# A change to a kernel

A Trainium2 kernel in Tile for eight cores. Each change is traced through the code before it is run; then its result is given, and at the end why.

## The inputs

From the reference program:

~~~python
kernel_name = 'mk_sandwich_d1_jaxref_r4_d56d23'
~~~

The reference program's inputs, by name, type and shape, before any split over the cores:

~~~text
L0_attn_x: bfloat16 [4, 1024, 512]
L0_attn_Wq: bfloat16 [512, 512]
L0_attn_Wk: bfloat16 [512, 128]
L0_attn_Wv: bfloat16 [512, 128]
L0_attn_Wo: bfloat16 [512, 512]
L0_ffn_gate_w: bfloat16 [64, 512]
L0_ffn_gate_up_proj: bfloat16 [64, 512, 384]
L0_ffn_down_proj: bfloat16 [64, 192, 512]
L0_ffn_shared_gate_w: bfloat16 [384, 512]
L0_ffn_shared_up_w: bfloat16 [384, 512]
L0_ffn_shared_down_w: bfloat16 [512, 384]
~~~

## The kernel

This version passes the check below. Parts that the changes do not touch are left out, as marked.

~~~python
import numpy as np
import concourse.bass as bass
import concourse.tile as tile
from concourse import mybir
from concourse.kernels.custom_comms.mesh import tile_mesh_allgather_device, tile_mesh_alltoall_device
G = [list(range(8))]
W8 = ("core_a", "core_b", "hbm")
BF = mybir.dt.bfloat16
F32 = mybir.dt.float32
I32 = mybir.dt.int32
U32 = mybir.dt.uint32
ALU = mybir.AluOpType
ACTF = mybir.ActivationFunctionType
AX = mybir.AxisListType
NB, S, D, E, CAP, I_, SI = 4, 1024, 512, 64, 128, 192, 384
T = NB * S
MAX_SUM = 1.0e20
EPS = 1e-5
def input_shard_spec():
    return {
        "L0_attn_x": (None, W8, None),
        "L0_attn_Wq": (None, W8),
        "L0_attn_Wk": (None, W8),
        "L0_attn_Wv": (None, W8),
        "L0_ffn_gate_up_proj": (W8, None, None),
        "L0_ffn_down_proj": (W8, None, None),
    }
def _tables():
    import ml_dtypes
    bf = ml_dtypes.bfloat16
    inv = 1.0 / 10000.0 ** (np.arange(8, dtype=np.float32) / 8)
    fr = np.outer(np.arange(S, dtype=np.float32), inv)
    c, s = np.cos(fr), np.sin(fr)
    rope = np.zeros((128, S), np.float32)
    for h in range(4):
        for d in range(16):
            rope[32 * h + d] = c[:, d // 2]
            rope[32 * h + 16 + d] = (-1.0 if d % 2 == 0 else 1.0) * s[:, d // 2]
    ident = np.eye(128, dtype=np.float32)
    tri = (np.arange(128)[:, None] <= np.arange(128)[None, :]).astype(np.float32)
    rep = np.zeros((128, 128), np.float32)
    for r in list(range(32)) + list(range(64, 96)):
        for cc in range(128):
            rep[r, cc] = 1.0 if r % 16 == cc % 16 else 0.0
    selb = np.zeros((128, 8, 128), np.float32)
    for e in range(8):
        for a in range(16):
            for b in range(8):
                selb[e * 16 + a, b, 8 * a + b] = 1.0
    diag = np.zeros((128, 8, 8), np.float32)
    for e in range(8):
        diag[e * 16:(e + 1) * 16, e, :] = 1.0
    iota16 = np.tile(np.arange(16, dtype=np.float32)[None], (128, 1))
    hsel = (np.arange(128)[:, None] // 32 == np.arange(4)[None, :]).astype(np.float32)
    lt8 = np.tile((np.arange(8)[None, :] < np.arange(8)[:, None]).astype(np.float32).reshape(1, 64), (128, 1))
    neg = (tri - 1.0) * 65536.0
    big = np.concatenate([ident, tri, rep, hsel, neg, selb.reshape(128, -1), diag.reshape(128, -1), iota16, lt8], 1).astype(bf)
    small = np.zeros((128, 40), np.float32)
    small[:, 0] = np.arange(128)
    small[:, 1] = T + 128 + np.arange(128)
    small[:, 8:40] = (np.arange(32) + 1)[None]
    return rope.astype(bf), big, small
def kernel(tc: tile.TileContext, ins: dict, outs: list) -> None:
    nc = tc.nc
    x, wq, wk, wv = (ins["L0_attn_" + k] for k in ("x", "Wq", "Wk", "Wv"))
    wo = ins["L0_attn_Wo"]
    gw, gup, dwn = ins["L0_ffn_gate_w"], ins["L0_ffn_gate_up_proj"], ins["L0_ffn_down_proj"]
    sg, su, sd = ins["L0_ffn_shared_gate_w"], ins["L0_ffn_shared_up_w"], ins["L0_ffn_shared_down_w"]
    rope_np, big_np, small_np = _tables()
    rope_d = nc.inline_tensor(rope_np, name="rope_tab")
    big_d = nc.inline_tensor(big_np, name="big_tab")
    small_d = nc.inline_tensor(small_np, name="small_tab")
    with (
        tc.sbuf_pool(name="const", bufs=1) as cp,
        tc.sbuf_pool(name="work", bufs=2) as wp,
        tc.sbuf_pool(name="ptile", bufs=5) as pp,
        tc.psum_pool(name="psS", bufs=2) as psS,
        tc.psum_pool(name="psA", bufs=1) as psA,
        tc.psum_pool(name="psM", bufs=3) as psM,
        tc.tile_pool(name="dram", bufs=1, space=bass.MemoryType.DRAM) as dp,
    ):
        xs = cp.tile([128, NB, D], BF, name="xs")
        xv = x[:, :, :].rearrange("b p d -> p b d")
        nc.sync.dma_start(out=xs[:, 0, :], in_=xv[:, 0, :])
        NCB = big_np.shape[1]
        big = cp.tile([128, NCB], BF, name="big")
        nc.scalar.dma_start(out=big[:, 0:516], in_=big_d[:, 0:516])
        wqs = cp.tile([128, 4, 64], BF, name="wqs")
        nc.scalar.dma_start(out=wqs[:], in_=wq[:, :].rearrange("(k p) c -> p k c", p=128))
        for b in range(1, NB):
            nc.sync.dma_start(out=xs[:, b, :], in_=xv[:, b, :])
        ident, tri, rep = big[:, 0:128], big[:, 128:256], big[:, 256:384]
        hsel = big[:, 384:388]
# ... lines 94 to 98 left out
        wks = cp.tile([128, 4, 16], BF, name="wks")
        nc.scalar.dma_start(out=wks[:], in_=wk[:, :].rearrange("(k p) c -> p k c", p=128))
        wb = cp.tile([128, 4, 64], BF, name="wb")
        nc.scalar.dma_start(out=wb[:, :, 32:48], in_=wv[:, :].rearrange("(k p) c -> p k c", p=128))
        rope = cp.tile([128, S], BF, name="rope")
        nc.scalar.dma_start(out=rope[:], in_=rope_d[:, :])
        ropk = cp.tile([128, 512], BF, name="ropk")
        for n in range(2):
            nc.scalar.dma_start(out=ropk[64 * n:64 * n + 32, :], in_=rope_d[0:32, 512 * n:512 * n + 512])
        mhalf = cp.tile([128, 4], F32, name="mhalf")
# ... lines 109 to 111 left out
        wa = cp.tile([128, 4, 4, 32], BF, name="wa")
# ... lines 113 to 121 left out
        xtab = dp.tile([T + 128, D], BF, name="xtab")
        ptab = dp.tile([T + 128, D], BF, name="ptab")
        xtab3 = dp.tile([T + 128, D], BF, name="xtab3")
        ptab3 = dp.tile([T + 128, D], BF, name="ptab3")
        def misc(shape, dt):
            return psM.tile(shape, dt, name="m", tag="m")
        def rstd(var, name):
            r = wp.tile([128, 1], F32, name=name)
            ve = wp.tile([128, 1], F32, name=name + "e")
            nc.vector.tensor_scalar(ve[:], var, EPS, None, ALU.add)
            nc.gpsimd.tensor_tensor(r[:], ve[:], mhalf[:, 0:1], ALU.pow)
            return r
        def lnstats(src, name):
            st = wp.tile([128, 6], F32, name=name + "s")
            nc.vector.bn_stats(st[:], src)
            mv = wp.tile([128, 2], F32, name=name + "mv")
            nc.vector.bn_aggr(mv[:], st[:])
            return mv, rstd(mv[:, 1:2], name + "r")
        def transpose4(src, name, bufs=2):
            ps = misc([128, 4, 128], BF)
            for k in range(4):
                nc.tensor.transpose(ps[:, k, :], src[:, 128 * k:128 * k + 128], ident)
            o = wp.tile([128, 4, 128], BF, name=name, bufs=bufs)
            nc.vector.tensor_copy(o[:], ps[:])
            return o
        state = [dict() for _ in range(NB)]
        mv0 = cp.tile([128, NB, 2], F32, name="mv0")
        r0 = cp.tile([128, NB], F32, name="r0")
        ve0 = cp.tile([128, NB], F32, name="ve0")
        xTs = []
        for grp in ((0,), (1, 2, 3)):
            lo, hi = grp[0], grp[-1] + 1
            for b in grp:
                st6 = wp.tile([128, 6], F32, name="st6")
# ... lines 156 to 159 left out
            for b in grp:
                xn = wp.tile([128, D], BF, name="xn", tag="xn2")
                nc.vector.tensor_scalar(xn[:], xs[:, b, :], mv0[:, b, 0:1], r0[:, b:b + 1], ALU.subtract, ALU.mult)
                xTs.append(transpose4(xn, "xT", bufs=4))
        for b in range(NB):
            xall = wp.tile([128, 8, 512], BF, name="xall", tag="b8", bufs=5)
            tile_mesh_allgather_device(tc, xall[:], xTs[b][:].rearrange("p k t -> p (k t)"),
                                       "R p f -> S p R f", replica_groups=G)
            state[b]["xall"] = xall
        xl = state[3]["xall"]
        small = cp.tile([128, 40], F32, name="small")
        wos = cp.tile([128, 4, D], BF, name="wos")
        gws = cp.tile([64, D], BF, name="gws")
        sgs = [pp.tile([128, D], BF, name=f"sg{c}", tag="xg", bufs=10) for c in range(3)]
        sus = [pp.tile([128, D], BF, name=f"su{c}", tag="xg", bufs=10) for c in range(3)]
        sds = [pp.tile([128, SI], BF, name=f"sd{c}", tag="xg", bufs=10) for c in range(4)]
        gus = cp.tile([128, 8, 4, SI], BF, name="gus")
        dns = cp.tile([96, 8, 2, D], BF, name="dns")
        zer = cp.tile([128, 1, D], BF, name="zer")
        ones = cp.tile([128, 128], BF, name="ones")
        nc.gpsimd.memset(ones[:], 1.0)
        nc.gpsimd.memset(zer[:], 0.0)
        vps = []
        for b in range(NB):
            vp = cp.tile([128, 8, 32], BF, name=f"vp{b}")
# ... lines 185 to 187 left out
        sentinel = dp.tile([128, 2], BF, name="sentinel")
        hold = nc.sync.dma_start(out=sentinel[:, :], in_=xl[:, 7, 0:2])
        with tc.issue_after(hold.ins):
            nc.sync.dma_start(out=big[:, 516:NCB], in_=big_d[:, 516:NCB])
            nc.sync.dma_start(out=small[:], in_=small_d[:, :])
            nc.sync.dma_start(out=gws[:], in_=gw[:, :])
            for k in range(4):
                nc.sync.dma_start(out=wos[:, k], in_=wo[128 * k:128 * k + 128, :])
            for c in range(3):
                nc.sync.dma_start(out=sgs[c][:], in_=sg[128 * c:128 * c + 128, :])
                nc.sync.dma_start(out=sus[c][:], in_=su[128 * c:128 * c + 128, :])
            for c in range(4):
                nc.sync.dma_start(out=sds[c][:], in_=sd[128 * c:128 * c + 128, :])
            for e in range(8):
                for k in range(4):
                    nc.sync.dma_start(out=gus[:, e, k], in_=gup[e, 128 * k:128 * k + 128, :])
                for k in range(2):
                    nc.sync.dma_start(out=dns[:, e, k], in_=dwn[e, 96 * k:96 * k + 96, :])
            nc.sync.dma_start(out=xtab[T:T + 128, :], in_=zer[:, 0, :])
            for i in range(12):
                nc.sync.dma_start(out=ptab[256 * i:256 * (i + 1), :].rearrange("(k p) d -> p k d", p=128),
                                  in_=zer[:].to_broadcast([128, 2, D]))
            nc.sync.dma_start(out=ptab[T:T + 128, :], in_=zer[:, 0, :])
            nc.sync.dma_start(out=xtab3[T:T + 128, :], in_=zer[:, 0, :])
            for i in range(12, 16):
                nc.sync.dma_start(out=ptab3[256 * i:256 * (i + 1), :].rearrange("(k p) d -> p k d", p=128),
                                  in_=zer[:].to_broadcast([128, 2, D]))
            nc.sync.dma_start(out=ptab3[T:T + 128, :], in_=zer[:, 0, :])
        sgT = cp.tile([128, 4, SI], BF, name="sgT")
        suT = cp.tile([128, 4, SI], BF, name="suT")
        sdT = cp.tile([128, 3, D], BF, name="sdT")
        gwT = cp.tile([128, 4, E], BF, name="gwT")
        def wT_gate():
            ps = misc([128, 4, 64], BF)
            for k in range(4):
                nc.tensor.transpose(ps[:, k, :], gws[:, 128 * k:128 * k + 128], ident[0:64, 0:64])
            nc.vector.tensor_copy(gwT[:], ps[:])
        def wT_up(src, dst, k):
            ps = misc([128, 3, 128], BF)
            for c in range(3):
                nc.tensor.transpose(ps[:, c, :], src[c][:, 128 * k:128 * k + 128], ident)
            nc.vector.tensor_copy(dst[:, k, :], ps[:].rearrange("p c t -> p (c t)"))
        def wT_down(k):
            ps = misc([128, 4, 128], BF)
            for c in range(4):
                nc.tensor.transpose(ps[:, c, :], sds[c][:, 128 * k:128 * k + 128], ident)
            nc.vector.tensor_copy(sdT[:, k, :], ps[:].rearrange("p c t -> p (c t)"))
        def qkv_units(b):
            st = state[b]
            st["qp"] = wp.tile([128, S], BF, name="qp")
            st["kb"] = wp.tile([128, 512], BF, name="kb")
            st["kp"] = wp.tile([128, S], BF, name="kp")
            half = {}
            def kv(hf):
                xa = st["xall"][:].rearrange("p r (k t) -> p k r t", k=4)
                if hf == 0:
                    half["k"] = misc([128, 512], F32)
                pb = half["k"]
                for k in (2 * hf, 2 * hf + 1):
                    for n in range(2):
                        nc.tensor.matmul(pb[64 * n:64 * n + 64, :].rearrange("p (r t) -> p r t", r=4), wb[:, k, :],
                                         xa[:, k, 4 * n:4 * n + 4, :], start=(k == 0), stop=(k == 3),
                                         skip_group_check=True)
                if hf:
                    nc.vector.tensor_tensor(st["kb"][:], pb[:], ropk[:], ALU.mult)
            def q(n, hf):
                xa = st["xall"][:].rearrange("p r (k t) -> p k r t", k=4)
                sl = slice(512 * n, 512 * n + 512)
                if hf == 0:
                    half["q"] = misc([128, 512], F32)
                ps = half["q"]
                for k in (2 * hf, 2 * hf + 1):
                    nc.tensor.matmul(ps[:].rearrange("p (r t) -> p r t", r=4), wa[:, k].rearrange("p h d -> p (h d)"),
                                     xa[:, k, 4 * n:4 * n + 4, :], start=(k == 0), stop=(k == 3))
                if hf:
                    nc.vector.tensor_tensor(st["qp"][:, sl], ps[:], rope[:, sl], ALU.mult)
            def krep(n):
                sl = slice(512 * n, 512 * n + 512)
                pk = misc([128, 512], F32)
                nc.tensor.matmul(pk[:], rep[64 * n:64 * n + 32, :], st["kb"][64 * n:64 * n + 32, :], start=True, stop=True)
                nc.vector.tensor_copy(st["kp"][:, sl], pk[:])
            def vrow(n):
                pv = misc([128, 4, 16], F32)
                for j in range(4):
                    rows = slice(64 * n + 32, 64 * n + 48)
                    nc.tensor.matmul(pv[:, j, :], st["kb"][rows, 128 * j:128 * j + 128], ident[rows, rows],
                                     start=True, stop=True)
                nc.vector.tensor_copy(vps[b][:, 4 * n:4 * n + 4, 0:16], pv[:])
# ... lines 276 to 278 left out
            for n in range(2):
                for hf in range(2):
                    units.append((0, .43, .6 * hf, lambda n=n, hf=hf: q(n, hf)))
                units += [(0, .22, .6, lambda n=n: krep(n)), (0, .22, .13, lambda n=n: vrow(n))]
            return units
        steps = []
        for b in range(NB):
            for J in range(2):
                js = [0, 1, 2, 3] if J == 0 else [4, 0, 5, 1, 6, 2, 7, 3]
                for n, j in enumerate(js):
                    steps.append((b, J, j, n == 0, n == len(js) - 1))
        accs = {}
        def s_exp(b, J, j, first, last, warm):
# ... lines 292 to 295 left out
            for hp in range(2):
                sp = psS.tile([128, 2, 512], F32, name="sp", tag="sp")
# ... lines 298 to 310 left out
                pt = pp.tile([128, 2, 512], BF, name="pt", bufs=5)
                nc.scalar.activation(pt[:, :, qo:512], sp[:, :, qo:512], ACTF.Exp, scale=0.25)
                pts.append(pt)
            return pts, qo
        def pv_step(b, J, j, first, last, pts, qo):
            if first:
                accs[(b, J)] = psA.tile([128, 512], F32, name="acc", tag="acc")
            acc = accs[(b, J)]
            for h in range(4):
                nc.tensor.matmul(acc[32 * h:32 * h + 32, qo:512], vps[b][:, j, :], pts[h // 2][:, h % 2, qo:512],
                                 start=first, stop=last, skip_group_check=True)
            if last:
                asb = wp.tile([128, 512], BF, name="asb")
                nc.vector.tensor_copy(asb[:], acc[:])
                state[b]["asb"] = asb
        def exact_attention(b):
# ... lines 327 to 329 left out
            with tc.If(fl > 0):
                sc = wp.tile([128, 2, 1024], F32, name="sc", tag="b8", bufs=5)
                pb = wp.tile([128, 4, 1024], BF, name="pb", tag="b8", bufs=5)
                ssb, kcol = sc[:, 0], sc[:, 1]
                prob, pT, bias = pb[:, 0], pb[:, 1].rearrange("p (j q) -> p j q", j=8), pb[:, 2]
                qi = wp.tile([128, 1], F32, name="qi", bufs=1)
                nc.gpsimd.iota(kcol, [[1, 1024]], base=0, channel_multiplier=0, allow_small_or_imprecise_dtypes=True)
                nc.gpsimd.iota(qi[:], [[1, 1]], base=0, channel_multiplier=1, allow_small_or_imprecise_dtypes=True)
                with tc.For_i(0, 8) as i:
                    nc.vector.tensor_scalar(bias, kcol, qi[:], -1.0e30, ALU.is_gt, ALU.mult)
                    for h in range(4):
                        qh = pb[:, 3, 128 * h:128 * h + 128]
                        nc.vector.tensor_scalar(qh, qp[:, bass.ds(i * 128, 128)], hsel[:, h:h + 1], None, ALU.mult)
                        sp = psS.tile([128, 2, 512], F32, name="sx", tag="sp")
# ... lines 344 to 346 left out
                        mx = wp.tile([128, 2], F32, name="mx", bufs=1)
# ... lines 348 to 350 left out
                        tp = psS.tile([128, 8, 128], BF, name="tx", tag="sp")
# ... lines 352 to 354 left out
                        po = psS.tile([128, 32], F32, name="px", tag="sp")
                        for j in range(8):
                            nc.tensor.matmul(po[:], pT[:, j, :], vps[b][:, j, :], start=(j == 0), stop=(j == 7))
                        rx = wp.tile([128, 1], F32, name="rx", bufs=1)
# ... lines 359 to 361 left out
        def norm_out(b, J):
            st = state[b]
            if "on" not in st:
                st["on"] = wp.tile([128, 8, 4, 16], BF, name="on")
            on, asb = st["on"], st["asb"]
            ps = misc([128, 4, 4, 32], F32)
            for i in range(4):
                nc.tensor.matmul(ps[:, i].rearrange("p h d -> p (h d)"), asb[:, 128 * i:128 * i + 128], ident,
                                 start=True, stop=True)
            rc = wp.tile([128, 4, 4, 1], F32, name="rc")
            nc.vector.reciprocal(rc[:], ps[:, :, :, 16:17])
            nc.vector.tensor_tensor(on[:, 4 * J:4 * J + 4], ps[:, :, :, 0:16],
                                    rc[:].to_broadcast([128, 4, 4, 16]), ALU.mult)
            if J == 0:
                st["out"] = wp.tile([128, 4], F32, name="outs")
            for c, sums in ((0, ps[:, :, :, 16:17]), (1, rc[:])):
                far = wp.tile([128, 4, 4, 1], BF, name="far")
                nc.vector.tensor_scalar(far[:], sums, MAX_SUM, 0.0, ALU.is_gt, ALU.add,
                                        accum_out=st["out"][:, 2 * J + c:2 * J + c + 1])
            if J == 1:
                ob = wp.tile([128, 1], BF, name="ob")
                with nc.allow_low_precision("small counts"):
                    nc.vector.tensor_reduce(ob[:], st["out"][:], AX.X, ALU.add)
                st["ob"] = ob
        def norm_flag(b):
            st = state[b]
            pf = misc([1, 1], F32)
            nc.tensor.matmul(pf[:], st["ob"][:], ones[:, 0:1], start=True, stop=True)
            fl = wp.tile([1, 1], I32, name="fl")
            nc.vector.tensor_scalar(fl[:], pf[:], 0.5, None, ALU.is_gt)
            st["fl"] = fl
        def norm_send(b):
            st = state[b]
            exact_attention(b)
            of = wp.tile([128, 8, 64], BF, name="of")
            tile_mesh_alltoall_device(tc, of[:], st["on"][:].rearrange("p i h d -> p i (h d)"), replica_groups=G)
            st["of"] = of
        mws = cp.tile([128, NB, 8, 16], BF, name="mws")
        def post_units(b):
            st = state[b]
            def u1():
                st["oT"] = transpose4(st["of"][:].rearrange("p r f -> p (r f)"), "oT")
            def u2(hf):
                if hf == 0:
                    st["y"] = misc([128, 512], F32)
                ps = st["y"]
                for k in (2 * hf, 2 * hf + 1):
                    nc.tensor.matmul(ps[:], st["oT"][:, k, :], wos[:, k, :], start=(k == 0), stop=(k == 3))
                if hf == 0:
                    return
                st["mv"], st["r"] = lnstats(ps[:], "lna")
            def u3():
                z = cp.tile([128, D], F32, name=f"z{b}")
                nc.vector.scalar_tensor_tensor(z[:], st["y"][:], st["r"][:], xs[:, b, :], ALU.mult, ALU.add)
                st["z"] = z
                st["mv2"], st["r2"] = lnstats(z[:], "lnb")
                mr = cp.tile([128, 1], F32, name=f"mr{b}")
                nc.vector.tensor_tensor(mr[:], st["mv"][:, 0:1], st["r"][:], ALU.mult)
                st["mr"] = mr
            def u4():
                xn2 = wp.tile([128, D], BF, name="xn2")
                nc.vector.tensor_scalar(xn2[:], st["z"][:], st["mv2"][:, 0:1], st["r2"][:], ALU.subtract, ALU.mult)
                st["xn2"] = xn2
                tab = xtab3 if b == NB - 1 else xtab
                dst = tab[S * b:S * b + S, :].rearrange("(r p) f -> p r f", p=128)
                tile_mesh_allgather_device(tc, dst, xn2[:], "R p f -> S p R f", replica_groups=G,
                                           stream="x")
            def u4b():
                st["x2T"] = transpose4(st["xn2"], "xT", bufs=4)
            def u5():
                pg = misc([128, E], F32)
                for k in range(4):
                    nc.tensor.matmul(pg[:], st["x2T"][:, k, :], gwT[:, k, :], start=(k == 0), stop=(k == 3))
                lg = wp.tile([128, E + 2], F32, name="lg")
                nc.vector.memset(lg[:, E:E + 2], -3.0e38)
                nc.vector.tensor_copy(lg[:, 0:E], pg[:])
                m8 = wp.tile([128, 8], F32, name="m8")
                nc.vector.max(m8[:], lg[:, 0:E])
                nm = wp.tile([128, 1], F32, name="nm")
                nc.vector.tensor_scalar(nm[:], m8[:, 0:1], -1.0, None, ALU.mult)
                nc.vector.memset(m8[:, 6:8], -3.0e38)
                lr = wp.tile([128, E + 2], F32, name="lr")
                nc.vector.match_replace(lr[:], m8[:], lg[:], 3.0e38)
                mw = wp.tile([128, 8, 16], BF, name="mw")
                lrv = lr[:, 0:E].rearrange("p (r e) -> p r e", r=8)
                nc.vector.tensor_scalar(mw[:, :, 0:8], lrv, 1.0e38, None, ALU.is_ge)
                ex = wp.tile([128, E], F32, name="ex")
                es = wp.tile([128, 1], F32, name="es")
                nc.scalar.activation(ex[:], lg[:, 0:E], ACTF.Exp, bias=nm[:], accum_out=es[:])
                st["mw"], st["ex"], st["es"] = mw, ex, es
            def u6():
                mw = st["mw"]
                rs = wp.tile([128, 1], F32, name="rs")
                nc.vector.reciprocal(rs[:], st["es"][:])
                nc.vector.scalar_tensor_tensor(mw[:, :, 8:16], st["ex"][:].rearrange("p (r e) -> p r e", r=8), rs[:],
                                               mw[:, :, 0:8], ALU.mult, ALU.mult)
                tile_mesh_alltoall_device(tc, mws[:, b], mw[:], replica_groups=G, stream="w")
            return [(0, .22, .35, u1), (0, .43, 0, lambda: u2(0)), (0, .43, .85, lambda: u2(1)), (.6, 0, 1.7, u3), (.6, 0, .5, u4), (0, .22, .35, u4b),
                    (0, .25, 1.1, u5), (.5, 0, .4, u6)]
        def shared_units(b):
            st = state[b]
            def s1():
                st["sg"] = psS.tile([128, 2, 512], F32, name="shg", tag="sp")
                ps = st["sg"][:, 0, 0:384].rearrange("p (c t) -> p c t", c=3)
                for c in range(3):
                    for k in range(4):
                        nc.tensor.matmul(ps[:, c, :], sgT[:, k, 128 * c:128 * c + 128], st["x2T"][:, k, :],
                                         start=(k == 0), stop=(k == 3))
                th = wp.tile([128, 3, 128], F32, name="th", bufs=1)
                nc.scalar.activation(th[:], ps, ACTF.Tanh, scale=0.5)
                st["th"] = th
            def s2():
                pg = st["sg"][:, 0, 0:384].rearrange("p (c t) -> p c t", c=3)
                pu = st["sg"][:, 1, 0:384].rearrange("p (c t) -> p c t", c=3)
                for c in range(3):
                    for k in range(4):
                        nc.tensor.matmul(pu[:, c, :], suT[:, k, 128 * c:128 * c + 128], st["x2T"][:, k, :],
                                         start=(k == 0), stop=(k == 3))
                tg = wp.tile([128, 3, 128], F32, name="tg", bufs=1)
                nc.vector.scalar_tensor_tensor(tg[:], st["th"][:], 1.0, pg, ALU.add, ALU.mult)
                hs = cp.tile([128, 3, 128], BF, name=f"hs{b}")
                nc.vector.scalar_tensor_tensor(hs[:], tg[:], 0.5, pu, ALU.mult, ALU.mult)
                st["hs"] = hs
            return [(0, .65, .4, s1), (0, .65, 1.0, s2)]
        msum = [None]
        def route_units(b, tail):
            st = state[b]
            M = mws[:, b]
            big_eng = nc.vector if tail else nc.gpsimd
            def r1():
                C = misc([128, 8, 8], F32)
                nc.tensor.matmul(C[:], tri, M[:, :, 0:8], start=True, stop=False, skip_group_check=True)
                if b:
                    nc.tensor.matmul(C[:], ones[:], msum[0][:].unsqueeze(1).to_broadcast([128, 8, 8]),
                                     start=False, stop=False, skip_group_check=True)
                for t in range(7):
                    n = 7 - t
                    nc.tensor.matmul(C[:, t + 1:8, :], ones[:], M[:, t:t + 1, 0:8].to_broadcast([128, n, 8]),
                                     start=False, stop=(t == 6), skip_group_check=True)
                pos = wp.tile([128, 8, 8], I32, name="pos")
                nc.vector.tensor_tensor(pos[:], C[:], M[:, :, 0:8], ALU.mult)
                nc.vector.tensor_scalar(pos[:], pos[:], 1, None, ALU.subtract)
                hl_i = wp.tile([128, 2, 64], I32, name="hli")
# ... lines 505 to 507 left out
                hl = wp.tile([128, 2, 64], BF, name="hl")
                nc.vector.tensor_copy(hl[:], hl_i[:])
                st["hl"] = hl
                if b + 1 < NB:
                    with nc.allow_low_precision("counts up to 32 are exact in bf16"):
                        ms = wp.tile([128, 8], BF, name="ms")
# ... lines 514 to 517 left out
            def r2a():
                hl = st["hl"]
                HI = wp.tile([128, 64, 16], BF, name="HI", bufs=3)
                nc.vector.tensor_tensor(HI[:], hl[:, 0].unsqueeze(2).to_broadcast([128, 64, 16]),
                                      iota16.unsqueeze(1).to_broadcast([128, 64, 16]), ALU.is_equal)
                st["HI"] = HI
            def r2():
                HI, hl = st["HI"], st["hl"]
                LO = wp.tile([128, 64, 8], BF, name="LO", bufs=1)
                nc.vector.tensor_tensor(LO[:], hl[:, 1].unsqueeze(2).to_broadcast([128, 64, 8]),
                                      iota16[:, 0:8].unsqueeze(1).to_broadcast([128, 64, 8]), ALU.is_equal)
                LV = wp.tile([128, 8, 3, 8, 8], BF, name="LV", bufs=3)
                LOt = LO[:].rearrange("p (t e) b -> p t (e b)", t=8)
                big_eng.tensor_tensor(LV[:, :, 0].rearrange("p t e b -> p t (e b)"), LOt,
                                      small[:, 8 + 8 * b:16 + 8 * b].unsqueeze(2).to_broadcast([128, 8, 64]), ALU.mult)
                nc.vector.tensor_scalar(LV[:, :, 1].rearrange("p t e b -> p t (e b)"), LOt, small[:, 0:1], None, ALU.mult)
                big_eng.tensor_tensor(LV[:, :, 2], LO[:].rearrange("p (t e) b -> p t e b", t=8),
                                      M[:, :, 8:16].unsqueeze(3).to_broadcast([128, 8, 8, 8]), ALU.mult)
                st["HI"], st["LV"] = HI, LV
            return [(4.0, .5, 1.2, r1), (0, 0, 1.2, r2a), (0, 0, 1.0, r2)]
        def slot_units(b0, nb, res):
            tl = {}
            def acc(b):
                if b == b0:
                    tl["G"] = misc([128, 3, 64], F32)
                HIt = state[b]["HI"][:].rearrange("p (t e) a -> p t (e a)", t=8)
                LV = state[b]["LV"]
                for t in range(8):
                    nc.tensor.matmul(tl["G"][:], HIt[:, t, :], LV[:, t].rearrange("p v e b -> p v (e b)"),
                                     start=(b == b0 and t == 0), stop=(b == b0 + nb - 1 and t == 7))
                if b == b0 + nb - 1:
                    tl["gm"] = wp.tile([128, 3, 64], BF, name="gm")
                    nc.vector.tensor_tensor(tl["gm"][:], tl["G"][:], diag.unsqueeze(1).to_broadcast([128, 3, 64]), ALU.mult)
            def fold():
                R = misc([128, 3, 8], F32)
# ... lines 553 to 555 left out
                rs = wp.tile([128, 3, 8], F32, name="rsb")
                if b0 == NB - 1:
                    pt = wp.tile([128, 3, 8, 8], F32, name="pick", bufs=1)
                    nc.vector.tensor_tensor(pt[:], R[:].unsqueeze(2).to_broadcast([128, 3, 8, 8]),
                                            ae["P"][:].unsqueeze(1).to_broadcast([128, 3, 8, 8]), ALU.mult)
                    nc.vector.tensor_reduce(rs[:], pt[:], AX.X, ALU.add)
                else:
                    nc.vector.tensor_copy(rs[:], R[:])
                inv = wp.tile([128, 8], F32, name="inv")
                nc.vector.tensor_scalar(inv[:], rs[:, 0], 0.5, small[:, 1:2], ALU.is_lt, ALU.mult)
                ia = wp.tile([128, 8], F32, name="ia")
                nc.vector.scalar_tensor_tensor(ia[:], rs[:, 0], 128.0, rs[:, 1], ALU.mult, ALU.add)
                idx = wp.tile([128, 8], U32, name="idx")
                nc.vector.scalar_tensor_tensor(idx[:], ia[:], -128.0, inv[:], ALU.add, ALU.add)
                wsl = wp.tile([128, 8], F32, name="wsl")
                nc.vector.tensor_scalar(wsl[:], rs[:, 2], 0.5, None, ALU.mult)
                res["idx"], res["wsl"] = idx, wsl
            return [(0, .65, .25 if b == b0 + nb - 1 else 0, lambda b=b: acc(b)) for b in range(b0, b0 + nb)] + [(0, .6, 1.1, fold)]
        def gathers(idx, tab=xtab, es=range(8)):
            xgs = []
            for e in es:
                xg = pp.tile([128, D], BF, name="xg", tag="xg", bufs=10)
                nc.gpsimd.indirect_dma_start(xg[:], None, tab[:, :], bass.IndirectOffsetOnAxis(ap=idx[:, e:e + 1], axis=0))
                xgs.append(xg)
            return xgs
        def expert_pieces(n, trans, xT, wsl, outs, wid, after=None):
            gu, hd = {}, {}
            def up(e, half):
                if half == 0:
                    gu[e] = psS.tile([96, 2, 512], F32, name="gu", tag="sp")
                for c in (2 * half, 2 * half + 1):
                    for k in range(4):
                        nc.tensor.matmul(gu[e][:, half, 128 * (c % 2):128 * (c % 2) + 128], gus[:, wid(e), k, 96 * c:96 * c + 96], xT(e, k),
                                         start=(k == 0), stop=(k == 3))
                if half == 1:
                    th = wp.tile([96, 256], F32, name="eth")
                    nc.scalar.activation(th[:], gu[e][:, 0, 0:256], ACTF.Tanh, scale=0.5)
                    hd[e] = th
            def hidden(e):
                tg = wp.tile([96, 256], F32, name="etg")
                nc.vector.scalar_tensor_tensor(tg[:], hd[e][:], 1.0, gu[e][:, 0, 0:256], ALU.add, ALU.mult)
                h = wp.tile([96, 2, 128], BF, name="ehd")
                nc.vector.tensor_tensor(h[:].rearrange("p c s -> p (c s)"), tg[:], gu[e][:, 1, 0:256], ALU.mult)
                hd[e] = h
            def down(e):
                po = psA.tile([128, 512], F32, name="po", tag="acc")
                for c in range(2):
                    nc.tensor.matmul(po[:], hd[e][:, c, :], dns[:, wid(e), c, :], start=(c == 0), stop=(c == 1))
                if e % 2 == 0:
                    outs.append(pp.tile([128, 2, 512], BF, name="eo", tag="pt", bufs=5))
                nc.scalar.activation(outs[-1][:, e % 2, :], po[:], ACTF.Copy, scale=wsl(e))
            pieces = [(0, .22, .35, lambda: trans(0))] if trans else []
            for e in range(n):
                if trans and e < n - 1:
                    pieces.append((0, .22, .35, lambda e=e: trans(e + 1)))
                pieces.append((0, .5, 0, lambda e=e: up(e, 0)))
                pieces.append((0, .5, 0, lambda e=e: up(e, 1)))
                if e:
                    pieces.append((.2, .43, .75, lambda e=e: (down(e - 1), hidden(e), after(e - 1) if after else None)))
                else:
                    pieces.append((.2, 0, .75, lambda e=e: hidden(e)))
            pieces.append((.1, .43, 0, lambda: (down(n - 1), after(n - 1) if after else None)))
            return pieces
        ae = {}
        def active_experts():
            ms = msum[0]
            c1 = misc([128, 8], F32)
            nc.tensor.matmul(c1[:], ones[:], ms[:], start=True, stop=True)
            act = wp.tile([128, 8], F32, name="act", bufs=1)
            nc.vector.tensor_scalar(act[:], c1[:], CAP - 0.5, None, ALU.is_lt)
            t64 = wp.tile([128, 8, 8], F32, name="t64", bufs=1)
            nc.vector.tensor_tensor(t64[:], lt8, act[:].unsqueeze(1).to_broadcast([128, 8, 8]), ALU.mult)
            rk = wp.tile([128, 8], F32, name="rk", bufs=1)
            nc.vector.tensor_reduce(rk[:], t64[:], AX.X, ALU.add)
            nc.vector.scalar_tensor_tensor(rk[:], act[:], -100.0, rk[:], ALU.mult, ALU.add)
            ia = wp.tile([128, 8], F32, name="iam", bufs=1)
            nc.vector.tensor_scalar(ia[:], iota16[:, 0:8], 100.0, None, ALU.subtract)
            P = cp.tile([128, 8, 8], BF, name="P")
            nc.vector.tensor_tensor(P[:], rk[:].unsqueeze(1).to_broadcast([128, 8, 8]),
                                    ia[:].unsqueeze(2).to_broadcast([128, 8, 8]), ALU.is_equal)
            ids = cp.tile([128, 9], I32, name="ids")
            with nc.allow_low_precision("one-hot sums of small integers"):
                nc.vector.tensor_tensor(t64[:], P[:], iota16[:, 0:8].unsqueeze(1).to_broadcast([128, 8, 8]), ALU.mult)
                nc.vector.tensor_reduce(ids[:, 0:8], t64[:], AX.X, ALU.add)
                nc.vector.tensor_reduce(ids[:, 8:9], act[:], AX.X, ALU.add)
            ae["P"], ae["ids"] = P, ids
        def scatter(tab, idx, e, out):
            nc.gpsimd.indirect_dma_start(tab[:, :], bass.IndirectOffsetOnAxis(ap=idx[:, e:e + 1], axis=0),
                                         out, None, compute_op=ALU.add)
        def collect(bs):
            for b in bs:
                state[b]["pr"] = wp.tile([128, 8, D], BF, name="pr", tag="b8", bufs=5)
            prs = [state[b]["pr"] for b in bs]
            with tc.collective(replica_groups=G, shared_outs=[p[:] for p in prs], sems=len(bs), stream=("f", bs)) as cc:
                incs = [cc.remote_dma_broadcast_einops(
                    p[:], (ptab3 if b == 3 else ptab)[S * b:S * b + S, :].rearrange("(r p) f -> p r f", p=128), remote_sem=sem,
                    rearrange="R P S F -> S P R F") for b, p, sem in zip(bs, prs, cc.sems)]
                for p, sem, inc in zip(prs, cc.sems, incs):
                    cc.wait_inc(sem, inc, acquire=[p[:]])
        def shared_down(b, ps):
            st = state[b]
            st["fin"] = ps
            for k in range(3):
                nc.tensor.matmul(ps, st["hs"][:, k, :], sdT[:, k, :], start=(k == 0), stop=False)
        def final(b):
            st = state[b]
            pr, ps = st["pr"], st["fin"]
            for q in range(8):
                nc.tensor.matmul(ps, ident, pr[:, q, :], start=False, stop=(q == 7))
            sf = wp.tile([128, 6], F32, name="lnfs")
            nc.vector.bn_stats(sf[:], ps)
            mv = wp.tile([128, 2], F32, name="lnfmv")
            nc.vector.bn_aggr(mv[:], sf[:])
            ve = wp.tile([128, 1], F32, name="lnfe")
            nc.vector.tensor_scalar(ve[:], mv[:, 1:2], EPS, None, ALU.add)
            nc.scalar.activation(ve[:], ve[:], ACTF.Sqrt)
            rr = wp.tile([128, 1], F32, name="lnfr")
            nc.vector.reciprocal(rr[:], ve[:])
            y = wp.tile([128, D], F32, name="y", bufs=1)
            nc.vector.scalar_tensor_tensor(y[:], ps, rr[:], st["z"][:], ALU.mult, ALU.add)
            cc = wp.tile([128, 1], F32, name="cc")
            nc.vector.scalar_tensor_tensor(cc[:], mv[:, 0:1], rr[:], st["mr"][:], ALU.mult, ALU.add)
            yo = wp.tile([128, D], BF, name="yo", tag="xn2")
            nc.vector.tensor_scalar(yo[:], y[:], cc[:], None, ALU.subtract)
            ya = wp.tile([128, 8, D], BF, name="ya", tag="b8", bufs=5)
            tile_mesh_allgather_device(tc, ya[:], yo[:], "R p f -> S p R f",
                                       replica_groups=G, stream=("y", b % 2))
            nc.sync.dma_start(out=outs[0][b].rearrange("(r p) d -> p r d", p=128), in_=ya[:])
        FP = 1.05
        class Chain:
            def __init__(self, units, start):
                self.u, self.ready = list(units), start + units[0][0]
        est = {"pe": 0.0, "dve": 0.0}
        def emit(ch):
            _, p, d, fn = ch.u.pop(0)
            fn()
            done = ch.ready
            if p:
                done = est["pe"] = max(est["pe"], done) + p * FP
                done += .15
            if d:
                done = est["dve"] = max(est["dve"], done) + d
                done += .2
            if ch.u:
                ch.ready = done + ch.u[0][0]
            return done
        def fill(chains, limit, dlimit):
            again = True
            while again:
                again = False
                for ch in chains:
                    if not ch.u:
                        continue
                    _, p, d, _ = ch.u[0]
                    now = est["pe"] if p else max(est["pe"], est["dve"])
                    if ch.ready <= now and (not p or est["pe"] + p * FP <= limit) and est["dve"] + d <= dlimit:
                        emit(ch)
                        again = True
                        break
        wtail = [(0, .2, .3, lambda s_=s_, d_=d_, k=k: wT_up(s_, d_, k)) for s_, d_ in ((sgs, sgT), (sus, suT)) for k in range(4)]
        wtail += [(0, .25, .35, lambda k=k: wT_down(k)) for k in range(3)]
        eng = {mybir.EngineType.PE, mybir.EngineType.Activation, mybir.EngineType.DVE, mybir.EngineType.Pool}
        with tc.manual_schedule(engines=eng):
            e0 = e1 = 0.0
            qch = [Chain(qkv_units(0), 0.0), Chain(qkv_units(1), 0.0), None, None]
            def finish(ch, n):
                while len(ch.u) > n:
                    emit(ch)
            low = [Chain([(0, .15, .3, wT_gate)], 30.0)]
            res, xg1 = {}, []
            wsl1 = cp.tile([128, 8], F32, name="wsl1")
            wch = Chain(wtail, 40.0)
            def first_gathers():
                finish(wch, 0)
                nc.vector.tensor_copy(wsl1[:], res["wsl"][:])
                xg1.extend(gathers(res["idx"]))
            norms = []
            size = [(512 - 128 * max(0, j - 4 * J)) / 512 for _, J, j, _, _ in steps]
            warm = 512
            prev = None
            def add_norm(b, J, ready):
                units = [(0, .3, .9, lambda: norm_out(b, J))]
                if J:
                    units += [(.5, .05, .2, lambda: norm_flag(b)), (.7, 1.0, 0, lambda: norm_send(b))]
                norms.append((Chain(units, ready), b, J))
            def run_norms(limit):
                nonlocal low
                while norms and norms[0][0].ready <= limit:
                    ch, b, J = norms[0]
                    if J and len(ch.u) == 1:
                        finish(qch[b], 0)
                        if b == 0:
                            finish(qch[1], 0)
                    done = emit(ch)
                    if ch.u:
                        continue
                    norms.pop(0)
                    if J == 1 and b + 1 < NB:
                        if b + 2 < NB:
                            qch[b + 2] = Chain(qkv_units(b + 2), done)
                        more = []
                        if b == 2:
                            more = slot_units(0, 3, res) + [(0, 0, .2, first_gathers), (0, .1, 1.9, active_experts)]
                        low = low + [Chain(post_units(b) + route_units(b, b == 2) + more, done + (1.0 if b == 2 else 4.0))]
            for i, stp in enumerate(steps):
                b, J, j, first, last = stp
                if first:
# ... lines 763 to 771 left out
                est["pe"] = max(est["pe"], e1) + sc
                p1, e1 = e1, max(e0, est["pe"] + .25) + x
                if prev is not None:
                    pv_step(*prev[0], *prev[1])
                    est["pe"] = max(est["pe"], p1 + .2) + .25 * FP
                    if prev[0][4]:
                        est["dve"] = max(est["dve"], est["pe"] + .2) + .6
                        add_norm(*prev[0][:2], est["dve"] + .2)
                run_norms(est["pe"] + (1.0 if i >= 34 else 0))
                chs = low[:1]
                if len(low) > 1 and len(low[0].u) <= 7 and len(low[1].u) > len(low[0].u):
                    chs = chs + low[1:2]
                posts = chs
                chs = [c for c in qch[b:b + 2] if c] + ([wch] if b >= 2 else [])
                before = est["pe"]
                work = sum(u[1] for c in chs + posts for u in c.u) * FP
                lim = max(e1 - .4, est["pe"] + work * n / sum(size[i:12 * b + 12]))
                soft = .5 if b < 3 else 3.0
                fill(posts, lim + soft, max(lim, est["pe"]) + .8 + soft)
                fill(posts + chs, lim, max(lim, est["pe"]) + .8)
                low = [c for c in low if c.u]
                warm = int(min(1024, max(0, 2900 * x - 1024 * n - (512 if j >= 4 * J else 0) - 2400 * (est["pe"] - before))))
                prev = cur
            pv_step(*prev[0], *prev[1])
            est["pe"] = max(est["pe"], e1) + .4
            est["dve"] = max(est["dve"], est["pe"]) + .6
            add_norm(3, 1, est["dve"] + .2)
            run_norms(1e9)
            t0 = est["pe"]
            xT1, sent, scattered, pool = {}, [], [0], [0.0]
            res3, xg3, regs, outs1 = {}, {}, {}, []
            def trans1(e):
                xT1[e] = transpose4(xg1[e] if e < 8 else xg3[e - 8], "xgT")
            def load(g):
                for a in range(4 * g, 4 * g + 4):
                    regs[a] = nc.values_load(ae["ids"][0:1, a:a + 1], engines={mybir.EngineType.PE}, min_val=0, max_val=7)
            def passes(order):
                outs = []
                def after(i):
                    sent.append((order[i], outs[i // 2][:, i % 2, :], est["pe"] + 1.0))
                def wcol(i):
                    e = order[i]
                    return wsl1[:, e:e + 1] if e < 8 else res3["wsl"][:, e - 8:e - 7]
                def wid(i):
                    return order[i] if order[i] < 8 else bass.ds(regs[order[i] - 8], 1)
                return expert_pieces(len(order), lambda i: trans1(order[i]), lambda i, k: xT1[order[i]][:, k, :],
                                     wcol, outs, wid, after)
            def scatters(now):
                while scattered[0] < len(sent) and (now is None or max(pool[0], sent[scattered[0]][2]) <= now):
                    e, out, _ = sent[scattered[0]]
                    if e < 8:
                        scatter(ptab, res["idx"], e, out)
                    else:
                        scatter(ptab3, res3["idx"], e - 8, out)
                    scattered[0] += 1
                    pool[0] = (now or est["pe"]) + 1.5
            def run_main(A, others):
                while A.u:
                    _, p, d, _ = A.u[0]
                    tgt = max(A.ready, est["pe"] if p else 0)
                    fill(others, max(tgt, est["pe"]) + .3, max(tgt, est["dve"]) + .6)
                    if A.u[0][1] and est["pe"] < A.ready:
                        nxt = min([c.ready for c in others if c.u] + [A.ready])
                        if est["pe"] < nxt < A.ready:
                            est["pe"] = nxt
                            scatters(est["pe"])
                            continue
                    scatters(max(est["pe"], A.ready))
                    emit(A)
            left = [u for c in low for u in c.u]
            lead = low[0].ready - (left[0][0] if left else 0) if left else t0
            first = passes([0, 1, 2, 8, 3, 9, 4, 10, 5, 11, 6, 7])
            cut = 9
            bchain = Chain(left, lead)
            hchain = Chain([u for b in range(3) for u in shared_units(b)], t0)
            finish(wch, 0)
            run_main(Chain(post_units(3), t0 + 5.5), [bchain, hchain])
            hchain.u.extend(shared_units(3))
            finish(hchain, 0)
            finish(bchain, 0)
            units = route_units(3, True) + slot_units(3, 1, res3)
            bchain = Chain(first, est["pe"])
            for n, u in enumerate(units):
                u[3]()
                if n == 2:
                    finish(bchain, len(first) - 3)
            xg3.update(enumerate(gathers(res3["idx"], xtab3, range(4))))
            finish(bchain, len(first) - cut)
            load(0)
            while bchain.u:
                emit(bchain)
                scatters(None)
            nact = nc.values_load(ae["ids"][0:1, 8:9], min_val=0, max_val=8)
            with tc.If(nact > 4):
                load(1)
                xg3.update(enumerate(gathers(res3["idx"], xtab3, range(4, 8)), 4))
                for u in passes([12, 13, 14, 15]):
                    u[3]()
                scatters(None)
            collect((3, 0, 1, 2))
            for b in (3, 0, 1):
                shared_down(b, misc([128, 512], F32)[:])
            for b in (3, 0, 1, 2):
                if b == 2:
                    shared_down(b, misc([128, 512], F32)[:])
                final(b)
~~~

## The check

Each version is built for the chip and then run in the instruction-level simulator with its race detector on. The run must end, and the outputs must be finite and agree with the reference within bounds. A version can fail by a data race, a semaphore race, a deadlock, NaN or inf, wrong values, a read of memory that it has not written, or a refusal by the build. The simulator fills memory that was never written with NaN and refuses most reads of bytes that still belong to an earlier tile. Tile gives a tile its slot at its first write; tiles of one tag take their slots in the order in which the code first writes them, while other ready work may be reordered; a deadlock over slots is found when the kernel is built.

## Change 1, to the kernel above

~~~diff
--- before.py
+++ after.py
@@ -2,6 +2,7 @@
 import concourse.bass as bass
 import concourse.tile as tile
 from concourse import mybir
+from concourse.replica_groups import PhysicalAddress, get_dma_mask_from_physical, logical_to_physical_core_id
 from concourse.kernels.custom_comms.mesh import tile_mesh_allgather_device, tile_mesh_alltoall_device
 G = [list(range(8))]
 W8 = ("core_a", "core_b", "hbm")
@@ -677,10 +678,16 @@
             nc.vector.scalar_tensor_tensor(cc[:], mv[:, 0:1], rr[:], st["mr"][:], ALU.mult, ALU.add)
             yo = wp.tile([128, D], BF, name="yo", tag="xn2")
             nc.vector.tensor_scalar(yo[:], y[:], cc[:], None, ALU.subtract)
-            ya = wp.tile([128, 8, D], BF, name="ya", tag="b8", bufs=5)
-            tile_mesh_allgather_device(tc, ya[:], yo[:], "R p f -> S p R f",
-                                       replica_groups=G, stream=("y", b % 2))
-            nc.sync.dma_start(out=outs[0][b].rearrange("(r p) d -> p r d", p=128), in_=ya[:])
+            return yo
+        def to_rank0(cc, sem, ya, yo):
+            for arm in tc.SwitchCoreId([mybir.EngineType.Pool]):
+                r = arm.logical % 8
+                phys = [logical_to_physical_core_id(arm.logical - r + q, arm.node_id_4) for q in range(8)]
+                dst = PhysicalAddress.from_phys(phys[0], node_id=arm.node_id_4)
+                masks = [get_dma_mask_from_physical(p, phys[0]) for p in phys]
+                cc.remote_dma(ya[:, r, :], yo[:], remote_sem=sem, pid=dst.pnc, routing_id=dst.rid, dma_engine_mask=masks[r])
+                if r == 0:
+                    cc.wait_inc(sem, sum(m.bit_count() for m in masks), acquire=[ya])
         FP = 1.05
         class Chain:
             def __init__(self, units, start):
@@ -871,7 +878,13 @@
             collect((3, 0, 1, 2))
             for b in (3, 0, 1):
                 shared_down(b, misc([128, 512], F32)[:])
-            for b in (3, 0, 1, 2):
-                if b == 2:
-                    shared_down(b, misc([128, 512], F32)[:])
-                final(b)
+            gv = gus[:].rearrange("p e k i -> p (e k i)")
+            yas = [wp.tile([128, 8, D], BF, name="ya", tag="b8", bufs=5)[:]]
+            yas += [gv[:, 8 * D * n:8 * D * n + 8 * D].rearrange("p (r d) -> p r d", r=8) for n in range(3)]
+            with tc.collective(replica_groups=G, shared_outs=yas, sems=4, stream="y") as cc:
+                for n, b in enumerate((3, 0, 1, 2)):
+                    if b == 2:
+                        shared_down(b, misc([128, 512], F32)[:])
+                    yo = final(b)
+                    to_rank0(cc, cc.sems[n], yas[n], yo)
+                    nc.sync.dma_start(out=outs[0][b].rearrange("(r p) d -> p r d", p=128), in_=yas[n])
~~~

### Trace

1. The diff, hunk by hunk.
   - Import hunk: adds `PhysicalAddress`, `get_dma_mask_from_physical` and `logical_to_physical_core_id`.
   - `final`: loses the `ya` tile (tag `b8`), the allgather on streams `("y", b % 2)` and the output DMA. It now returns `yo` (tag `xn2`, two slots).
   - `to_rank0`: new. It switches on the core id on Pool, sends `yo` to `ya[:, r, :]` of rank 0, and waits only where `r == 0`.
   - Tail: `yas` is one `b8` tile plus three views of `gus`. One collective uses four semaphores, with `final`, `to_rank0` and an output DMA in each trip.

2. Shapes of the views. `gus` is [128, 8, 4, 384], which is 12288 elements per partition. `8 * D` is 4096. The slices are 0:4096, 4096:8192 and 8192:12288, so they end exactly at 12288. Each becomes [128, 8, 512], like the `b8` tile. The output view `(r p) d -> p r d` with p=128 is also [128, 8, 512]. The operands fit, and no SBUF is added.

3. Slots of `b8`. First writes run in code order: four `xall`, four pairs of `sc` and `pb`, four `pr`, then `ya`. That makes `ya` the seventeenth tile of five slots. The four `pr` are live until their `final`, which leaves one slot for `ya`. Only one new tile is asked for, where the old code asked for four. Could the tail deadlock on slots? `ya` needs an earlier tile released, and that tile is `pb` or older, whose readers all precede. No cycle follows from this tag.

4. `yo` and `xn2`. The trips run b = 3, 0, 1, 2, so the third `yo` takes the slot of the first. Its overwriting must follow the read by the first `cc.remote_dma(ya[:, r, :], yo[:], ...)`. That source is an ordinary operand of a traced instruction, so the slot's release depends on it. The `b == 3` send need not have reached a wait on its own core for that. No missing edge shows.

5. PSUM at the tail. `shared_down` takes three `misc` tiles for b = 3, 0, 1, filling the three slots of tag `m`. The fourth is taken at trip n = 3, after `final(3)` has read the first. `final` releases its PSUM after `y` is formed from `ps` and `rr`. This is the old order, so each accumulation group still opens with `start=(k == 0)` in its own bank.

6. May peers write rank 0's `gus` while its matmuls still read weights? The readers are `up` in the two passes, the last being `[12, 13, 14, 15]` under `tc.If(nact > 4)`. All come before the collective in code order. `shared_outs=yas` hands these very ranges to the collective, whose ready signal the peers wait for. With the views named there, rank 0's readiness depends on its earlier readers. Nothing in the tail reads `gus` as weights. On the printed lines this closes.

7. Semaphores on rank 0. For trip 0, r = 0..7 each send one slice with `dma_engine_mask=masks[r]` to `cc.sems[0]`. The wait is for `sum(m.bit_count() for m in masks)`, computed with the same eight masks. If each participating engine posts one, the count is met only when all eight have landed. The four trips use four semaphores, so one trip's increments cannot meet another's wait. The Trainium skill page on DMA warns of in-flight transfers sharing one semaphore: eight share this one, but the wait is for their full total, so no partial fill passes. This closes for rank 0.

8. Destinations. Rank r writes row r, so the slices 0..7 are disjoint, and rank 0's own row comes from its own send. For r = 0 the output DMA follows `acquire=[ya]`. Rank 0 gets correct rows for b = 3, 0, 1 and 2.

9. Ranks 1 to 7. The output line is outside the switch: `nc.sync.dma_start(out=outs[0][b]..., in_=yas[n])`. Each core runs it. Who writes `yas[0]` on rank 3, for example? Its arm has `cc.remote_dma` with `pid=dst.pnc`, and `dst` comes from `phys[0]`, so the bytes land on rank 0. No peer addresses rank 3, and `wait_inc` with `acquire` is skipped because `r == 0` is false. Before the change, the allgather `R p f -> S p R f` filled `ya` on every core.

10. What does that read find? For n = 0 the source is the `b8` tile. On ranks 1 to 7 its bytes were last written under an earlier tile, such as `xall`, or under a `pb` or `sc` whose block was perhaps skipped. Nothing writes them under the name `ya`. The check refuses most reads of bytes that still belong to an earlier tile. Could being listed in `shared_outs` count as a write? It declares the range open to remote writes, and no printed line puts data there on those cores. The suspicion stays open as a failure at trip 0.

11. Trips 1 to 3 on ranks 1 to 7. The sources are the `gus` views, which hold expert weights loaded by `gus[:, e, k]`. Those reads are of written memory under the same tile, so they are not refused. They put weights into `outs[0][0]`, `outs[0][1]` and `outs[0][2]` of those cores. If every core's output is compared, the values are wrong. If only rank 0's is used, they do no harm. The printed code has no output spec that decides this.

12. Waits lost with the removed block. The allgather carried its own completion wait on each core. Ranks 1 to 7 now issue the output DMA without one. No peer writes their `yas`, so there is no race, only stale content.

13. Weighing. Rank 0's path holds: shapes, disjoint rows, summed wait, and views declared to the collective. The fault met first is the unguarded output DMA on ranks 1 to 7, which at n = 0 reads a fresh `b8` tile that those cores never wrote. Wrong outputs on those cores come behind it. What could still let the version pass is that the collective claims `ya` on every core and that only rank 0's output counts. The forecast is a refused read of another tile's bytes.

Verdict before the run: it reads memory that it has not written, or goes out of bounds (chance of passing: 42 in 100).

### Result

The version read memory that it had not written, or went out of bounds.

~~~text
concourse.bass_interp.WorkerFailure: Worker process crashed during simulation: 2 (exit code 1), 3 (exit code 1), 4 (exit code 1), 5 (exit code 1), 6 (exit code 1), 7 (exit code 1), 8 (exit code 1)
Worker 2 raised RuntimeError: Attempt to read data for sbuf tensor ya_3663 (id: 499) accessed memory that's potentially conflicting with
- xall_203 (line 166, id: 30)
(The other workers' errors are in this exception's `raised`, and on stderr.)
~~~

## Trying a fix

Step 10 found it. Workers 2 to 8, likely ranks 1 to 7, crash; worker 2 names `ya_3663` over bytes of `xall_203`. The unguarded `nc.sync.dma_start` reads `yas[n]` in all four trips, so this repair confines it to `r == 0`, where rows arrive.

~~~diff
--- before.py
+++ after.py
@@ -680,5 +680,5 @@
             nc.vector.tensor_scalar(yo[:], y[:], cc[:], None, ALU.subtract)
             return yo
-        def to_rank0(cc, sem, ya, yo):
+        def to_rank0(cc, sem, ya, yo, out):
             for arm in tc.SwitchCoreId([mybir.EngineType.Pool]):
                 r = arm.logical % 8
@@ -689,4 +689,5 @@
                 if r == 0:
                     cc.wait_inc(sem, sum(m.bit_count() for m in masks), acquire=[ya])
+                    nc.gpsimd.dma_start(out=out, in_=ya)
         FP = 1.05
         class Chain:
@@ -887,4 +888,3 @@
                         shared_down(b, misc([128, 512], F32)[:])
                     yo = final(b)
-                    to_rank0(cc, cc.sems[n], yas[n], yo)
-                    nc.sync.dma_start(out=outs[0][b].rearrange("(r p) d -> p r d", p=128), in_=yas[n])
+                    to_rank0(cc, cc.sems[n], yas[n], yo, outs[0][b].rearrange("(r p) d -> p r d", p=128))
~~~

Only rank 0 now reads `yas[n]`, inside the arm after `wait_inc`, so the read waits for that arm's count. The copy is issued from Pool, the engine the switch names. Pool on rank 0 then holds its next send, but no peer waits for that send, so no cycle follows. Ranks 1 to 7 leave their output unwritten: if the check compares it, the version fails. A second fault in masks or counts may also have been hidden. Chance of passing: 66 in 100.

The patched version passed the check.

The run confirms that confining the read to rank 0 removes the fault; the patched version was not run on a chip. It also shows that the check does not need the outputs of ranks 1 to 7, which now stay unwritten. The patch gives up an overlap: on rank 0, Pool's copy waits for all eight rows before Pool issues the next trip's send. No other printed place needs mending.

## Why change 1 failed

The deciding rule comes from the check: it refuses most reads of bytes that still belong to an earlier tile, this DMA's read among them. Before the change, the allgather `R p f -> S p R f` filled `ya` on every core, so a copy out on every core was right. Being named in `shared_outs` supplies no data. By the code, rank 0's rows do not depend on the stale bytes on the other ranks; there a chip would copy whatever the slot held.

The trace in hindsight. The forecast was right. Steps 9 and 10 decided it: "No peer addresses rank 3" and "Nothing writes them under the name `ya`".

Step 12, "Ranks 1 to 7 now issue the output DMA without one", is false. In the failing version that DMA follows the join, so it waits for the largest count over the arms, and the join pads the other cores up to it; the wait simply brings them no data. Step 1's "waits only where `r == 0`" is false too: `wait_inc` only declares a count, and the later read waits. In the patched version that read stands inside the arm and waits for the arm's own count.

Step 7's "If each participating engine posts one" is a condition that no printed line proves; the patched version keeps the same sum and ends. The result settles step 10's doubt over `shared_outs`. Step 11's weights in the outputs of ranks 1 to 7 are gone in the patched version, since those ranks no longer copy anything out.

To carry over. When an all-core gather is narrowed to one receiving rank, check every later read of the receive buffer that still runs on all cores: on the other ranks the new tile needs a writer of its own, or the read must move inside the receiving arm.
